# A change to a kernel

A Trainium2 kernel in raw Bass for eight cores. Each change is traced through the code before it is run; then its result is given, and at the end why.

## The inputs

From the reference program:

~~~python
kernel_name = 'mk_sandwich_d1_jaxref_1024_da24b4'
~~~

The reference program's inputs, by name, type and shape, before any split over the cores:

~~~text
L0_attn_input_sequence: float32 [16, 4096, 1024]
L0_attn_steps_raw: float32 [256]
L0_attn_G_raw: float32 [256]
L0_attn_A_raw: float32 [256]
L0_attn_B_mat: float32 [256, 1024, 2]
L0_attn_C_mat: float32 [1024, 256, 2]
L0_attn_D_vec: float32 [1024]
L0_ffn_w1: float32 [4096, 1024]
L0_ffn_b1: float32 [4096]
L0_ffn_w2: float32 [1024, 4096]
L0_ffn_b2: float32 [1024]
~~~

## The kernel

This version passes the check below. Parts that the changes do not touch are left out, as marked.

~~~python
import numpy as np
from contextlib import ExitStack
import concourse.bass as bass
import concourse.mybir as mybir
from concourse.bass_utils import run_bass_kernel_spmd
F32 = mybir.dt.float32
BF16 = mybir.dt.bfloat16
FP8 = mybir.dt.float8e4
AF = mybir.ActivationFunctionType
ALU = mybir.AluOpType
H = 1024
P = 256
HF = 4096
# ... lines 14 to 19 stand in the diff
        self.n = 0
        self.at = {}
        self.final = False
    def did(self, *name):
        self.n += 1
        if name:
            self.at[name] = self.n
        return self.n
# ... lines 28 to 37 left out
def build_program(nc: bass.Bass, L=4096, SEQS=2):
    NCH = L // T
    NU = NCH * SEQS
# ... lines 41 to 48 left out
    d_b1 = nc.dram_tensor("b1", [HF], F32, kind="ExternalInput").ap()
# ... lines 50 to 53 left out
    s_w1 = nc.dram_tensor("scr_w1", [8, 128, 8 * 512], FP8, kind="Internal").ap()
    es = ExitStack()
    with es:
        def sb(name, shape, dt):
            return es.enter_context(nc.sbuf_tensor(name, shape, dt))
        cB = sb("cB", [128, 8 * 512], BF16)
        cC = sb("cC", [128, 4 * H], BF16)
        gab = sb("gab", [128, 4 * T], F32)
        gG = sb("gG", [128, 4 * T], F32)
        drep = sb("drep", [128, H], BF16)
        b2rep = sb("b2rep", [128, H], F32)
        a2rep = sb("a2rep", [128, H], F32)
        b1col = sb("b1col", [128, 32], F32)
        a1col = sb("a1col", [128, 32], F32)
# ... lines 68 to 71 left out
        w1r = [sb(f"w1r{r}", [128, 8 * 512], FP8) for r in range(3)]
        w2r = sb("w2r", [128, 32 * H], FP8)
        gel = sb("gel", [128, 32 * T], BF16)
        XS = sb("xs", [128, NSLOT * H], F32)
# ... lines 76 to 78 left out
        n1fm = sb("n1fm", [128, 8 * T], BF16)
        n2fm = sb("n2fm", [128, 8 * T], BF16)
        n2tm = [sb(f"n2tm{r}", [128, H], BF16) for r in range(2)]
        U = sb("u", [128, 4 * T], F32)
        ys = sb("ys", [128, 4 * T], BF16)
# ... lines 84 to 89 left out
        wst = [sb(f"wst{r}", [128, H], F32) for r in range(3)]
# ... lines 91 to 94 left out
        dlc = [sb(f"dlc{s}", [128, 4], F32) for s in range(SEQS)]
        dls = [sb(f"dls{s}", [128, 4], F32) for s in range(SEQS)]
        pce = sb("pce", [128, 4], F32)
        pse = sb("pse", [128, 4], F32)
        tt1 = sb("tt1", [128, 4], F32)
# ... lines 100 to 105 stand in the diff
        pt = [p.ap().bitcast(BF16) for p in ptf]
        def sem(name):
            return es.enter_context(nc.semaphore(name))
        pe_done = sem("pe_done")
        dve_done = sem("dve_done")
        act_done = sem("act_done")
        gp_done = sem("gp_done")
# ... lines 113 to 119 stand in the diff
        d_st = [sem(f"d_st{r}") for r in range(NSLOT)]
        d_t1 = sem("d_t1")
        d_t3 = [sem(f"d_t3{r}") for r in range(2)]
        E_, V_, A_, G_ = Tally(), Tally(), Tally(), Tally()
        stageF = gel.ap().bitcast(F32)
        bcF = w2r.ap().bitcast(F32)
# ... lines 126 to 146 stand in the diff
        PV = {"steps_raw": 0, "G_raw": 2, "A_raw": 4}
        for k, nme in enumerate(("steps", "S", "r2", "r", "rinv", "alpha", "tau", "cth", "s2th",
# ... lines 149 to 152 left out
        def pvh(nme, h):
            return pv[:, PV[nme] + h:PV[nme] + h + 1]
        def sp_program(e):
            def load_xl(v, i):
                k = 4 * v + i
                if k >= 6:
                    e.wait_ge(act_done, A_["ap", 1, (k - 2) // 4, (k - 2) % 4])
                e.dma_start(out=xl[k % 2][:, :], in_=dram_tile(d_x, v, i)).then_inc(d_xl[k % 2], 16)
            def load_xs(v, m):
                k = 4 * v + m
# ... lines 163 to 169 stand in the diff
                e.wait_ge(dve_done, V_["out", u, m])
                e.dma_start(out=dram_tile(d_out, u, m), in_=slot(u, m)).then_inc(d_st[k], 16)
# ... lines 172 to 178 stand in the diff
                    e.wait_ge(act_done, A_["wabs", back])
                src = (d_w1[j * 128:(j + 1) * 128, :] if j < 32 else
                       d_w2[(j - 32) // 4 * 128:((j - 32) // 4 + 1) * 128, (j % 4) * 1024:(j % 4 + 1) * 1024])
# ... lines 182 to 200 stand in the diff
                e.wait_ge(act_done, A_["ap", 2, v, m])
                if m == 0:
                    e.wait_ge(pe_done, E_["f1", v - 1, 31])
                e.dma_start(out=n2fm.ap().rearrange("q (k j) -> q k j", k=8)[:, :, m * 128:(m + 1) * 128],
                            in_=n2tm[m % 2][:, :], transpose=True).then_inc(d_t3[m % 2], 16)
# ... lines 206 to 208 left out
            e.dma_start(out=pool[0][4:6, 0:128], in_=d_A.rearrange("(h p) -> h p", p=128)).then_inc(d_par, 16)
# ... lines 210 to 270 stand in the diff
                store(u - 1, 2)
# ... lines 272 to 310 left out
        def gp_program(e):
# ... lines 312 to 331 left out
            e.tensor_tensor(pva("rinv"), pva("r2"), mhalf[:, :], ALU.pow).then_inc(gp_done, 1)
            G_.did("rinv")
            for m in range(4):
# ... lines 335 to 367 stand in the diff
                ln(4, u - 1, 3)
# ... lines 369 to 389 left out
        def pe_program(e):
# ... lines 391 to 415 left out
            def pump(n):
                for j in range(wn[0], min(64, wn[0] + n)):
                    e.wait_ge(*staged(j))
                    s = stage(j)
                    for h in range(2):
                        four([s[:, (4 * h + k) * 128:(4 * h + k + 1) * 128] for k in range(4)], "w", j, h)
                wn[0] = min(64, wn[0] + n)
            def t1(v, i):
                e.wait_ge(act_done, A_["ap", 1, v, i])
                eight([n1tm[:, i * H + k * 128:i * H + (k + 1) * 128] for k in range(8)], "t1", v, i)
# ... lines 426 to 435 stand in the diff
                elif v == 1:
                    e.wait_ge(dve_done, V_["mix", 0, b + 2])
                elif v >= 2:
                    e.wait_ge(act_done, A_["gelu", v - 2, 30 + b])
                    if v == 2:
                        e.wait_ge(dve_done, V_["a2rep"])
                for k in range(8):
                    mm = e.matmul(bps(v, b), cB[:, k * 512 + b * 128:k * 512 + (b + 1) * 128],
                                  n1fm[:, k * T:(k + 1) * T], start=(k == 0), stop=(k == 7))
# ... lines 445 to 460 stand in the diff
                                      ys[:, kb * T + m * 128:kb * T + (m + 1) * 128],
                                      cC[:, kb * H + ng * 512:kb * H + (ng + 1) * 512],
                                      start=(kb == 0), stop=(kb == 3))
                mm.then_inc(pe_done, 1)
                E_.did("c", v, m)
            def ffn1(u, hb):
                g = 8 * u + hb // 4
                hbq = hb % 4
                if hbq == 0:
# ... lines 470 to 486 stand in the diff
                for k in range(8):
                    mm = e.matmul(pb[hb % 2][:, :], w[:, k * 512 + hbq * 128:k * 512 + (hbq + 1) * 128],
# ... lines 489 to 494 stand in the diff
                        e.wait_ge(act_done, A_["gelu", u, 29])
                    if m >= 2:
                        e.wait_ge(dve_done, V_["evA", u, m - 2])
                    elif u + 1 < NU:
                        e.wait_ge(dve_done, V_["mix", u + 1, 2 + m])
# ... lines 500 to 503 left out
                for ng in range(2):
                    mm = e.matmul(pcm[m % 2][:, ng * 512:(ng + 1) * 512],
# ... lines 506 to 518 left out
            for ng in range(2):
                mm = e.matmul(pcm[1][:, ng * 512:(ng + 1) * 512], ys[0:1, 1024:1152], ys[0:1, ng * 512:(ng + 1) * 512],
# ... lines 521 to 523 left out
            for ng in range(2):
                mm = e.matmul(pcm[0][:, ng * 512:(ng + 1) * 512], pool[0][0:1, 128:256],
                              XS[0:1, 6 * H + ng * 512:6 * H + (ng + 1) * 512], start=True, stop=True)
            mm.then_inc(pe_done, 1)
# ... lines 528 to 530 left out
            def b_turn(t_, pbk):
                e.wait_ge(act_done, A_["b16", pbk])
# ... lines 533 to 579 stand in the diff
                    if m == 0 and hb == 20:
                        e.wait_ge(dve_done, V_["dia"])
                        e.wait_ge(act_done, A_["gelu", 0, 31])
                        for ng in range(2):
                            mm = e.matmul(pb[ng][:, :], wst[1][:, 0:128], wst[0][:, ng * 512:(ng + 1) * 512],
                                          start=True, stop=True)
                        mm.then_inc(pe_done, 1)
# ... lines 587 to 606 left out
        def act_program(e):
            wn = [0]
            def pump(n):
                for j in range(wn[0], min(64, wn[0] + n)):
# ... lines 611 to 625 stand in the diff
                        e.activation(dst, ptf[BANK.get(("w", j, h), 0)][:, :].rearrange("q (k j) -> q k j", k=4), AF.Sign,
# ... lines 627 to 637 left out
            def t1_out(v, i):
                e.wait_ge(pe_done, E_["t1", v, i])
                e.copy(n1fm.ap().rearrange("q (k j) -> q k j", k=8)[:, :, i * 128:(i + 1) * 128],
                       pt[BANK.get(("t1", v, i), 0)].rearrange("q (k j) -> q k j", k=8)).then_inc(act_done, 1)
                A_.did("evac", "t1", v, i)
            def b_out(k):
                e.wait_ge(pe_done, E_["cB", k])
                e.copy(cB.ap().rearrange("q (k j) -> q k j", k=8)[:, :, k * 128:(k + 1) * 128],
                       pt[BANK.get(("cB", k), 0)].rearrange("q (k j) -> q k j", k=8)).then_inc(act_done, 1)
                A_.did("evac", "cB", k)
# ... lines 648 to 652 left out
            def b_scale(h):
                e.wait_ge(dve_done, V_["fscale"])
                e.wait_ge(d_BC[0], 32)
                e.activation(n2fm[:, h * 2048:(h + 1) * 2048], bcF[:, h * 2048:(h + 1) * 2048], AF.Identity,
                             scale=pvh("fscale", h)).then_inc(act_done, 1)
                A_.did("b16", h)
            def apply(L_, v, m, dst, src):
                k = 4 * (L_ - 1) + m
                e.wait_ge(gp_done, G_["ln", L_, v, m])
                e.activation(dst, src, AF.Identity, scale=rsn[:, 2 * k:2 * k + 1],
                             bias=rsn[:, 2 * k + 1:2 * k + 2]).then_inc(act_done, 1)
                A_.did("ap", L_, v, m)
            def n1(v, i):
                if v >= 1:
                    e.wait_ge(dve_done, V_["mix", v - 1, i])
                apply(1, v, i, n1tm[:, i * H:(i + 1) * H], slot(0, i) if v == 0 else xl[(4 * v + i) % 2][:, :])
            def n2(v, m):
# ... lines 670 to 673 left out
                elif m >= 2:
                    e.wait_ge(pe_done, E_["t3", 0, m - 2])
                elif v == 1:
                    e.wait_ge(pe_done, E_["t3", 0, m + 2])
                apply(2, v, m, n2tm[m % 2][:, :], slot(v, m))
            def mixed(v, m):
# ... lines 680 to 689 stand in the diff
            e.wait_ge(dve_done, V_["pv"])
            e.activation(pva("steps"), pva("steps_raw"), AF.Sigmoid).then_inc(act_done, 1)
            A_.did("sig")
            e.wait_ge(pe_done, E_["drep"])
            e.copy(drep[:, :], pcm[1][:, :]).then_inc(act_done, 1)
            A_.did("drep")
            e.wait_ge(dve_done, V_["tanhin"])
            e.activation(pva("alpha"), pva("tmpb"), AF.Tanh, scale=1.0 / 1.99).then_inc(act_done, 1)
            A_.did("tanh")
            e.wait_ge(pe_done, E_["b2rep"])
            e.copy(b2rep[:, :], pcm[0][:, :]).then_inc(act_done, 1)
# ... lines 701 to 746 stand in the diff
            if NU > 2:
                n1(2, 0)
# ... lines 749 to 797 left out
        def dve_program(e):
            sn = [0]
            M, A, S = ALU.mult, ALU.add, ALU.subtract
            def after(mark):
                e.wait_ge(dve_done, mark)
            def tt(out, in0, in1, op, *name):
                if V_.n:
                    e.wait_ge(dve_done, V_.n)
                e.tensor_tensor(out, in0, in1, op).then_inc(dve_done, 1)
                return V_.did(*name)
            def ts(out, in0, s1, s2, op0, op1, *name):
                if V_.n:
                    e.wait_ge(dve_done, V_.n)
                e.tensor_scalar(out, in0, s1, s2, op0, op1).then_inc(dve_done, 1)
                return V_.did(*name)
            def cp(out, in_, *name):
                if V_.n:
                    e.wait_ge(dve_done, V_.n)
                e.tensor_copy(out, in_).then_inc(dve_done, 1)
                return V_.did(*name)
# ... lines 818 to 832 left out
            def wabs(*js):
                for j in js:
                    e.wait_ge(pe_done, E_["w", j, 1])
                    e.tensor_reduce(a2acc[:, j - 32:j - 31], stage(j), mybir.AxisListType.X, A,
                                    apply_absolute_value=True).then_inc(dve_done, 1)
                    V_.did("wabs", j)
# ... lines 839 to 854 left out
            def stats1(v, i):
                k = 4 * v + i
                if v == 0:
                    e.wait_ge(d_xs[k], 16)
                    stats(1, v, i, slot(0, i))
                else:
                    e.wait_ge(d_xl[k % 2], 16 * (k // 2 - 1))
                    stats(1, v, i, xl[k % 2])
            def n2fm_in(v, m):
                evac(n2fm.ap().rearrange("q (k j) -> q k j", k=8)[:, :, m * 128:(m + 1) * 128], "t3", v, m)
            def dterm(v, i):
                if v == 0:
                    e.wait_ge(pe_done, E_["t1", 0, i])
                elif i == 0:
                    e.wait_ge(d_t1, 64 * v)
                e.tensor_tensor(n1tm[:, i * H:(i + 1) * H], drep[:, :], n1tm[:, i * H:(i + 1) * H], M).then_inc(dve_done, 1)
                V_.did("dt", v, i)
# ... lines 872 to 875 left out
            def umul(v, b):
                e.wait_ge(pe_done, E_["bu", v, b])
                if b >= 2 or v >= 1:
                    after(V_["ys", v if b >= 2 else v - 1, (b + 2) % 4])
                hp = b % 2
                e.tensor_tensor(u1(b), bps(v, b), gab[:, hp * T:(hp + 1) * T], M).then_inc(dve_done, 1)
# ... lines 882 to 887 stand in the diff
                e.tensor_tensor_scan(u1(b), u1(b), u1(b), dlc[s][:, b:b + 1], A, ALU.bypass).then_inc(dve_done, 1)
                V_.did("sc1", v, b)
                after(V_["u", v, b])
                e.tensor_tensor_scan(u2(b), u2(b), u2(b), dls[s][:, b:b + 1], A, ALU.bypass).then_inc(dve_done, 1)
                V_.did("sc2", v, b)
                after(V_["sc1", v, b])
                e.tensor_copy(pce[:, b:b + 1], u1(b)[:, T - 1:T]).then_inc(dve_done, 1)
# ... lines 895 to 908 left out
            def carry(v):
                s = v % SEQS
                tt(tt1[:, :], cAT[:, :], pce[:, :], M)
                tt(tt2[:, :], cST[:, :], pse[:, :], M)
                tt(tt3[:, :], cAT[:, :], pse[:, :], M)
                tt(tt4[:, :], cBT[:, :], pce[:, :], M)
                tt(dlc[s][:, :], tt1[:, :], tt2[:, :], A)
                tt(dls[s][:, :], tt3[:, :], tt4[:, :], S)
            def mix(v, m):
# ... lines 918 to 925 stand in the diff
                    after(V_["out", v - 2, 2 + m])
                elif v >= 1:
                    after(V_["x1", v - 1, (2, 1, 0, 3)[m]])
                e.tensor_tensor(q[:, :], pcm[m % 2][:, :], n1tm[:, m * H:(m + 1) * H], A).then_inc(dve_done, 1)
                after(V_.did("mix", v, m))
                stats(3, v, m, q)
            def x1(v, m):
                k = 4 * v + m
                e.wait_ge(d_xs[k % NSLOT], 16 * (k // NSLOT + 1))
                e.wait_ge(act_done, A_["ap", 3, v, m])
                e.tensor_tensor(slot(v, m), slot(v, m), pool[PIX[m]][:, :], A).then_inc(dve_done, 1)
                after(V_.did("x1", v, m))
                stats(2, v, m, slot(v, m))
# ... lines 939 to 998 left out
            mul("w2cr", "w2cr", "steps")
            mul("w2cr", "w2cr", "rinv")
# ... lines 1001 to 1008 stand in the diff
            big2 = pool[1].ap()
            ms(gab[:, 0:1], 1.0)
            ms(gab[:, T:T + 1], 1.0)
            ms(gab[:, 2 * T:2 * T + 1], 0.0)
            ms(gab[:, 3 * T:3 * T + 1], 0.0)
# ... lines 1014 to 1021 stand in the diff
                t1v = big[:, 0:4 * n].rearrange("q (k h t) -> q k h t", k=2, h=2)
                t2v = big2[:, 0:4 * n].rearrange("q (k h t) -> q k h t", k=2, h=2)
                e.wait_ge(dve_done, V_.n)
                e.tensor_tensor(tt1[:, 0:2], g4[:, 1, :, w_ - 1], pva("ns2"), M).then_inc(dve_done, 1)
# ... lines 1026 to 1029 left out
                e.tensor_tensor(t2v[:, 1, :, :], g4[:, 0, :, 1:1 + n], bw.to_broadcast([128, 2, n]), M).then_inc(dve_done, 1)
                V_.did()
                after(b0)
                e.tensor_tensor(t2v[:, 0, :, :], g4[:, 1, :, 1:1 + n],
                                tt1[:, 0:2].unsqueeze(2).to_broadcast([128, 2, n]), M).then_inc(dve_done, 1)
                V_.did()
# ... lines 1036 to 1054 stand in the diff
            tt(cAT[:, 0:2], tt1[:, 0:2], tt2[:, 0:2], S)
            tt(tt1[:, 0:2], bt, a1, M)
            tt(tt2[:, 0:2], at, b1, M)
            tt(cBT[:, 0:2], tt1[:, 0:2], tt2[:, 0:2], A)
            cp(cAT[:, 2:4], cAT[:, 0:2])
# ... lines 1060 to 1143 stand in the diff
            tt(a2v[:, :, 0], a2v[:, :, 0], a2v[:, :, 1], A)
            ts(a2col[:, :], a2v[:, :, 0], 1.0 / HF, None, M, ALU.bypass)
# ... lines 1146 to 1275 left out
~~~

## The check

Each version is built for the chip and then run in the instruction-level simulator with its race detector on. The run must end, and the outputs must be finite and agree with the reference within bounds. A version can fail by a data race, a semaphore race, a deadlock, NaN or inf, wrong values, a read of memory that it has not written, or a refusal by the build. The simulator fills memory that was never written with NaN and refuses most reads of bytes that still belong to an earlier tile.

## Change 1, to the kernel above

~~~diff
--- before.py
+++ after.py
@@ -14,6 +14,7 @@
 T = 512
 EPS = 1e-5
 NSLOT = 7
+HT = 256
 SCRATCH = 1024
 class Tally:
     def __init__(self):
@@ -100,6 +101,7 @@
         tt2 = sb("tt2", [128, 4], F32)
         tt3 = sb("tt3", [128, 4], F32)
         tt4 = sb("tt4", [128, 4], F32)
+        one = [sb(f"one{k}", [128, 2], F32) for k in range(3)]
         pb = [es.enter_context(nc.psum_tensor(f"pb{r}", [128, 512], F32)) for r in range(2)]
         pcm = [es.enter_context(nc.psum_tensor(f"pc{r}", [128, 1024], F32)) for r in range(2)]
         ptf = [es.enter_context(nc.psum_tensor(f"pt{r}", [128, 512], F32)) for r in range(2)]
@@ -113,7 +115,7 @@
         d_par = sem("d_par")
         d_BC = [sem("d_B"), sem("d_C")]
         d_wst = [sem(f"d_wst{r}") for r in range(12)]
-        d_w1w = [sem(f"d_w1w{r}") for r in range(3)]
+        d_w1w = [sem(f"d_w1w{r}") for r in range(8)]
         d_w1s = [sem(f"d_w1r{r}") for r in range(3)]
         d_xl = [sem(f"d_xl{r}") for r in range(2)]
         d_xs = [sem(f"d_xs{r}") for r in range(NSLOT)]
@@ -126,21 +128,27 @@
         slots8 = XS.ap().bitcast(FP8)
         BANK = {}
         def stage(j):
+            if j < 16:
+                return stageF[:, (j % 8) * H:(j % 8 + 1) * H]
             if j < 32:
-                return stageF[:, (j % 8) * H:(j % 8 + 1) * H]
-            return wst[j % 4][:, :] if j % 4 < 3 else pool[2][:, :]
+                return bcF[:, (j % 8) * H:(j % 8 + 1) * H]
+            return wst[j % 4][:, :] if j % 4 < 3 else XS[:, 6 * H:7 * H]
         def staged(j):
             return (d_wst[j % 8], 16 * (j // 8 + 1)) if j < 32 else (d_wst[8 + j % 4], 16 * ((j - 32) // 4 + 1))
         def turned(p):
-            return slots8[:, (4 + p % 3) * 4 * H:(5 + p % 3) * 4 * H]
+            return w1r[p - 3].ap() if 3 <= p < 6 else slots8[:, (4 + p % 3) * 4 * H:(5 + p % 3) * 4 * H]
         def by_dve(j):
-            return j >= 32 and j % 2 == 0
+            return j >= 40 and j % 2 == 0
         def slot(u, m):
             k = (4 * u + m) % NSLOT
             return XS[:, k * H:(k + 1) * H]
         def dram_tile(d, u, m):
             c, s = u // SEQS, u % SEQS
             return d[s, c * T + m * 128:c * T + (m + 1) * 128, :]
+        def bhalf(b):
+            return pcm[b // 2][:, (b % 2) * 512:(b % 2) * 512 + HT]
+        def fhalf(hb):
+            return pb[hb % 2][:, 0:HT]
         def bps(v, b):
             return pcm[b % 2][:, 0:512] if v == 1 else pb[b % 2][:, :]
         PIX = (0, 1, 0, 2)
@@ -163,7 +171,12 @@
                 if k >= NSLOT:
                     e.wait_ge(d_st[k % NSLOT], 16 * (k // NSLOT))
                 elif k >= 4:
-                    e.wait_ge(d_w1w[k - 4], 16 * len(range(k - 4, 8, 3)))
+                    e.wait_ge(pe_done, E_["f1a", 31])
+                    e.wait_ge(d_w1w[k - 4], 16)
+                    if k < 6:
+                        e.wait_ge(d_w1w[k + 2], 16)
+                    else:
+                        e.wait_ge(act_done, A_["wabs", 63])
                 e.dma_start(out=slot(v, m), in_=dram_tile(d_x, v, m)).then_inc(d_xs[k % NSLOT], 16)
             def store(u, m):
                 k = (4 * u + m) % NSLOT
@@ -172,7 +185,12 @@
             def load_w(j):
                 back = j - 8 if j < 32 else j - 4
                 if j == 35:
-                    e.wait_ge(dve_done, V_["x1", 0, 3])
+                    e.wait_ge(pe_done, E_["f1a", 11])
+                    e.wait_ge(d_w1w[2], 16)
+                elif 16 <= j < 20:
+                    e.wait_ge(act_done, A_["b16", 1])
+                elif 20 <= j < 24:
+                    e.wait_ge(pe_done, E_["cC", 3, 1])
                 elif j >= 36 and by_dve(back):
                     e.wait_ge(dve_done, V_["wabs", back])
                 elif 8 <= j < 32 or j >= 36:
@@ -182,19 +200,22 @@
                 e.dma_start(out=stage(j), in_=src).then_inc(staged(j)[0], 16)
             def keep_w1(p):
                 e.wait_ge(act_done, A_["wsgn", 4 * p + 3, 1])
-                e.dma_start(out=s_w1[p, :, :], in_=turned(p)).then_inc(d_w1w[p % 3], 16)
+                e.dma_start(out=s_w1[p, :, :], in_=turned(p)).then_inc(d_w1w[p], 16)
             def load_w1(n):
                 if n >= 8 * NU:
                     return
                 if n >= 3:
                     e.wait_ge(pe_done, E_["f1", (n - 3) // 8, ((n - 3) % 8) * 4 + 3])
+                if n < 3:
+                    e.wait_ge(pe_done, E_["f1a", 4 * n + 15])
+                    e.wait_ge(d_w1w[n + 3], 16)
                 if n < 8:
-                    e.wait_ge(d_w1w[n % 3], 16 * (n // 3 + 1))
+                    e.wait_ge(d_w1w[n], 16)
                 e.dma_start(out=w1r[n % 3][:, :], in_=s_w1[n % 8, :, :]).then_inc(d_w1s[n % 3], 16)
             def turn1(w, i):
                 e.wait_ge(act_done, A_["ap", 1, w, i])
                 if i == 0:
-                    e.wait_ge(pe_done, E_["bu", w - 1, 3])
+                    e.wait_ge(pe_done, E_["bu", w - 1, 3] if w >= 2 else E_["bu", 0, 1, 3])
                 e.dma_start(out=n1fm.ap().rearrange("q (k j) -> q k j", k=8)[:, :, i * 128:(i + 1) * 128],
                             in_=n1tm[:, i * H:(i + 1) * H], transpose=True).then_inc(d_t1, 16)
             def turn3(v, m):
@@ -210,61 +231,69 @@
             e.dma_start(out=pool[0][32:64, 0:128], in_=d_b1.rearrange("(a p) -> a p", p=128)).then_inc(d_par, 16)
             e.dma_start(out=pool[2][0:1, :], in_=d_D[None, :]).then_inc(d_par, 16)
             e.dma_start(out=XS[0:1, 6 * H:7 * H], in_=d_b2[None, :]).then_inc(d_par, 16)
-            for m in range(4):
-                load_xs(0, m)
+            load_xs(0, 0)
+            load_xs(0, 1)
+            load_w(0)
+            load_w(1)
             for h in range(2):
                 e.dma_start(out=bcF[:, h * 2048:(h + 1) * 2048],
                             in_=d_B[h * 128:(h + 1) * 128, :, :].rearrange("p h t -> p (h t)")).then_inc(d_BC[0], 16)
-            for j in range(8):
+            for j in range(2, 6):
                 load_w(j)
             e.dma_start(out=bcF[:, 4096:8192].rearrange("p (db qt) -> p db qt", db=8),
                         in_=d_C.rearrange("(db p) q t -> p db (q t)", p=128)).then_inc(d_BC[1], 16)
+            load_w(6)
+            load_w(7)
+            load_xs(0, 2)
+            load_xs(0, 3)
             for j in range(8, 32):
                 load_w(j)
                 if j % 4 == 3 and j >= 11:
                     keep_w1((j - 11) // 4)
-                if j >= 27 and j < 30:
-                    load_w1(j - 27)
-            if NU > 1:
-                load_xl(1, 0)
-                load_xl(1, 1)
-            for j in range(32, 64):
-                if j == 35:
-                    keep_w1(6)
+                if j in (20, 21):
+                    load_xl(1, j - 20)
+            load_w(32)
+            load_w(33)
+            load_w(34)
+            keep_w1(6)
+            load_w(35)
+            load_w1(0)
+            keep_w1(7)
+            load_w(36)
+            load_w1(1)
+            load_w(37)
+            load_w1(2)
+            load_w(38)
+            load_w(39)
+            turn1(1, 0)
+            turn1(1, 1)
+            load_xl(1, 2)
+            load_xl(1, 3)
+            load_xs(1, 0)
+            load_xs(1, 1)
+            for j in range(40, 64):
                 load_w(j)
-                if j == 35:
-                    keep_w1(7)
-                if j in (36, 39, 44, 49, 54, 59):
-                    load_w1((36, 39, 44, 49, 54, 59).index(j) + 3)
-                if j == 38 and NU > 1:
-                    load_xl(1, 2)
-                if j == 39 and NU > 1:
-                    load_xl(1, 3)
-                if j in (40, 41, 45, 46) and NU > 1:
-                    turn1(1, (40, 41, 45, 46).index(j))
-                if j in (45, 46, 47) and NU > 1:
-                    load_xs(1, j - 45)
-            for n in (9, 10):
+                if j in (43, 46, 49, 52, 55):
+                    load_w1((43, 46, 49, 52, 55).index(j) + 3)
+                if j in (44, 45):
+                    turn1(1, j - 42)
+            for n in range(8, 11):
                 load_w1(n)
-            if NU > 2:
-                load_xl(2, 0)
-                load_xl(2, 1)
-                load_xl(2, 2)
-                load_xl(2, 3)
-                turn1(2, 0)
-                turn1(2, 1)
-            if NU > 1:
-                turn3(1, 0)
-                turn3(1, 1)
-            if NU > 2:
-                turn1(2, 2)
-                turn1(2, 3)
-            if NU > 1:
-                turn3(1, 2)
+            load_xs(1, 2)
+            load_xl(2, 0)
+            load_xl(2, 1)
+            load_xl(2, 2)
+            load_xl(2, 3)
+            turn1(2, 0)
+            turn1(2, 1)
+            turn3(1, 0)
+            turn3(1, 1)
+            turn1(2, 2)
+            turn1(2, 3)
+            turn3(1, 2)
             store(0, 0)
-            if NU > 1:
-                load_xs(1, 3)
-                turn3(1, 3)
+            load_xs(1, 3)
+            turn3(1, 3)
             store(0, 1)
             for u in range(1, NU):
                 v, w = u + 1, u + 2
@@ -335,33 +364,30 @@
                 ln(1, 0, m)
             ln(3, 0, 0)
             ln(3, 0, 1)
+            ln(2, 0, 0)
+            ln(2, 0, 1)
+            ln(1, 1, 0)
+            ln(1, 1, 1)
             ln(3, 0, 2)
-            ln(2, 0, 0)
             ln(3, 0, 3)
-            ln(2, 0, 1)
             ln(2, 0, 2)
             ln(2, 0, 3)
-            if NU > 1:
-                for i in range(4):
-                    ln(1, 1, i)
-                ln(3, 1, 0)
-                ln(3, 1, 1)
-                ln(2, 1, 0)
-                ln(3, 1, 2)
-                ln(3, 1, 3)
-            if NU > 2:
-                ln(1, 2, 0)
-                ln(1, 2, 1)
-            if NU > 1:
-                ln(2, 1, 1)
-                ln(2, 1, 2)
+            ln(1, 1, 2)
+            ln(1, 1, 3)
+            ln(3, 1, 0)
+            ln(3, 1, 1)
+            ln(2, 1, 0)
+            ln(3, 1, 2)
+            ln(3, 1, 3)
+            ln(1, 2, 0)
+            ln(1, 2, 1)
+            ln(2, 1, 1)
+            ln(2, 1, 2)
             ln(4, 0, 0)
-            if NU > 2:
-                ln(1, 2, 2)
-                ln(1, 2, 3)
+            ln(1, 2, 2)
+            ln(1, 2, 3)
             ln(4, 0, 1)
-            if NU > 1:
-                ln(2, 1, 3)
+            ln(2, 1, 3)
             ln(4, 0, 2)
             for u in range(1, NU):
                 v, w = u + 1, u + 2
@@ -426,10 +452,21 @@
             def t3(v, m):
                 e.wait_ge(act_done, A_["ap", 2, v, m])
                 eight([n2tm[m % 2][:, k * 128:(k + 1) * 128] for k in range(8)], "t3", v, m)
+            def b_half(h, b):
+                if b == 0:
+                    e.wait_ge(act_done, A_["evac", "t1", 0, 2 * h + 1])
+                    e.wait_ge(act_done, A_["evac", "cB", 3])
+                if h == 1 and b % 2 == 0:
+                    e.wait_ge(dve_done, V_["mix", 0, b // 2])
+                elif b == 0:
+                    e.wait_ge(act_done, A_["b2rep"])
+                for k in range(8):
+                    mm = e.matmul(bhalf(b), cB[:, k * 512 + b * 128:k * 512 + (b + 1) * 128],
+                                  n1fm[:, k * T + h * HT:k * T + (h + 1) * HT], start=(k == 0), stop=(k == 7))
+                mm.then_inc(pe_done, 1)
+                E_.did("bu", 0, h, b)
             def b_group(v, b):
-                if b == 0 and v == 0:
-                    e.wait_ge(act_done, A_["evac", "t1", 0, 3])
-                elif b == 0:
+                if b == 0:
                     e.wait_ge(d_t1, 64 * v)
                 if b >= 2:
                     e.wait_ge(dve_done, V_["u", v, b - 2])
@@ -445,16 +482,16 @@
                 mm.then_inc(pe_done, 1)
                 E_.did("bu", v, b)
             def c_tile(v, m):
-                if m == 0:
+                if v == 0:
+                    e.wait_ge(dve_done, V_["ysh", m // 2, 3])
+                elif m == 0:
                     e.wait_ge(dve_done, V_["ys", v, 3])
-                if m >= 2:
+                if v >= 1 and m >= 2:
                     e.wait_ge(dve_done, V_["mix", v, m - 2])
                 elif v >= 2:
                     e.wait_ge(dve_done, V_["evA", v - 2, 2 + m])
                 elif v == 1:
                     e.wait_ge(dve_done, V_["u", 1, 2 + m])
-                else:
-                    e.wait_ge(act_done, A_["b2rep"])
                 for kb in range(4):
                     for ng in range(2):
                         mm = e.matmul(pcm[m % 2][:, ng * 512:(ng + 1) * 512],
@@ -470,17 +507,11 @@
                     e.wait_ge(d_w1s[g % 3], 16 * (g // 3 + 1))
                 if hb >= 2:
                     e.wait_ge(act_done, A_["gelu", u, hb - 2])
-                elif u == 0:
-                    e.wait_ge(dve_done, V_["u", 0, 2 + hb])
                 elif u + 1 < NU:
                     e.wait_ge(dve_done, V_["u", u + 1, 2 + hb])
-                elif u >= 2:
+                else:
                     e.wait_ge(act_done, A_["gelu", u - 1, 30 + hb])
-                else:
-                    e.wait_ge(dve_done, V_["a2rep"])
-                if hb == 0 and u == 0:
-                    e.wait_ge(dve_done, V_["evac", "t3", 0, 3])
-                elif hb == 0:
+                if hb == 0:
                     e.wait_ge(d_t3[0], 32 * u)
                     e.wait_ge(d_t3[1], 32 * u)
                 w = w1r[g % 3]
@@ -489,6 +520,35 @@
                                   n2fm[:, k * T:(k + 1) * T], start=(k == 0), stop=(k == 7))
                 mm.then_inc(pe_done, 1)
                 E_.did("f1", u, hb)
+            def ffn1a(hb):
+                p, hbq = hb // 4, hb % 4
+                e.wait_ge(act_done, A_["wsgn", hb, 1])
+                if hb >= 2:
+                    e.wait_ge(act_done, A_["gelua", hb - 2])
+                if hb == 0:
+                    e.wait_ge(dve_done, V_["evac", "t3", 0, 1])
+                w = turned(p)
+                for k in range(8):
+                    mm = e.matmul(fhalf(hb), w[:, k * 512 + hbq * 128:k * 512 + (hbq + 1) * 128],
+                                  n2fm[:, k * T:k * T + HT], start=(k == 0), stop=(k == 7))
+                mm.then_inc(pe_done, 1)
+                E_.did("f1a", hb)
+            def ffn1b(hb):
+                g, hbq = hb // 4, hb % 4
+                if hbq == 0:
+                    e.wait_ge(d_w1s[g % 3], 16 * (g // 3 + 1))
+                if hb >= 2:
+                    e.wait_ge(act_done, A_["gelu", 0, hb - 2])
+                else:
+                    e.wait_ge(act_done, A_["gelua", 30 + hb])
+                if hb == 0:
+                    e.wait_ge(dve_done, V_["evac", "t3", 0, 3])
+                w = w1r[g % 3]
+                for k in range(8):
+                    mm = e.matmul(fhalf(hb), w[:, k * 512 + hbq * 128:k * 512 + (hbq + 1) * 128],
+                                  n2fm[:, k * T + HT:(k + 1) * T], start=(k == 0), stop=(k == 7))
+                mm.then_inc(pe_done, 1)
+                E_.did("f1", 0, hb)
             def ffn2(u, m, hb):
                 if hb == 0:
                     if m == 0:
@@ -533,47 +593,44 @@
                 eight([bview[:, pbk, hb * 128:(hb + 1) * 128, t_] for hb in range(8)], "cB", t_ * 2 + pbk)
             t1(0, 0)
             t1(0, 1)
-            b_turn(0, 0)
-            b_turn(0, 1)
-            t1(0, 2)
-            t1(0, 3)
-            b_turn(1, 0)
-            b_turn(1, 1)
-            for b in range(2):
-                b_group(0, b)
-            pump(8)
+            pump(2)
+            for k in range(4):
+                b_turn(k // 2, k % 2)
+            for b in range(4):
+                b_half(0, b)
+            pump(4)
             e.wait_ge(d_BC[1], 16)
             for kphi in range(4):
                 for h in range(2):
                     four([cview[:, 4 * h + db, (kphi % 2) * 128:(kphi % 2 + 1) * 128, kphi // 2] for db in range(4)],
                          "cC", kphi, h)
-            pump(2)
-            b_group(0, 2)
-            pump(2)
-            b_group(0, 3)
-            pump(8)
+            pump(6)
             c_tile(0, 0)
             c_tile(0, 1)
-            pump(1)
-            c_tile(0, 2)
-            pump(1)
-            c_tile(0, 3)
             pump(2)
             t3(0, 0)
-            pump(3)
             t3(0, 1)
-            pump(3)
+            pump(2)
+            t1(0, 2)
+            t1(0, 3)
+            for hb in range(32):
+                ffn1a(hb)
+                if hb < 16 or hb % 2 == 0:
+                    pump(1)
+                if hb in (17, 18, 19, 20):
+                    b_half(1, hb - 17)
+                if hb in (29, 31):
+                    c_tile(0, 2 + (29, 31).index(hb))
             t3(0, 2)
-            pump(2)
             t3(0, 3)
             for hb in range(32):
-                ffn1(0, hb)
-                pump(1)
-                if NU > 1:
-                    if hb in (15, 16, 18, 20):
-                        b_group(1, (15, 16, 18, 20).index(hb))
-                    if hb in (27, 28, 30, 31):
-                        c_tile(1, (27, 28, 30, 31).index(hb))
+                ffn1b(hb)
+                if hb % 4 != 3:
+                    pump(1)
+                if hb in (8, 9, 11, 13):
+                    b_group(1, (8, 9, 11, 13).index(hb))
+                if hb in (27, 28, 30, 31):
+                    c_tile(1, (27, 28, 30, 31).index(hb))
             for m in range(4):
                 for hb in range(32):
                     ffn2(0, m, hb)
@@ -611,15 +668,16 @@
                     for h in range(2):
                         if j < 32:
                             p, hbq = j // 4, j % 4
-                            if hbq == 0 and p >= 3 and h == 0:
-                                e.wait_ge(d_w1w[p % 3], 16 * (p // 3))
+                            if hbq == 0 and p >= 6 and h == 0:
+                                e.wait_ge(pe_done, E_["f1a", 4 * p - 21])
+                                e.wait_ge(d_w1w[p - 6], 16)
                             elif j < 12 and hbq == 0 and h == 0:
                                 e.wait_ge(pe_done, E_["b2rep"])
                             dst = turned(p).rearrange("q (k j) -> q k j", k=8)[:, 4 * h:4 * h + 4, hbq * 128:(hbq + 1) * 128]
                         else:
                             db, q = (j - 32) // 4, j % 4
                             if j == 32 and h == 0:
-                                e.wait_ge(pe_done, E_["cC", 3, 1])
+                                e.wait_ge(act_done, A_["wabs", 31])
                             dst = w2r.ap().rearrange("q (b d) -> q b d", b=32)[:, q * 8 + 4 * h:q * 8 + 4 * h + 4,
                                                                              db * 128:(db + 1) * 128]
                         e.wait_ge(pe_done, E_["w", j, h])
@@ -680,10 +738,20 @@
                 apply(3, v, m, pool[PIX[m]][:, :], pool[PIX[m]][:, :])
             def last(u, m):
                 apply(4, u, m, pool[m % 2][:, :], pool[m % 2][:, :])
+            def gelu_half(h, hb):
+                if h == 0:
+                    e.wait_ge(pe_done, E_["f1a", hb])
+                    e.wait_ge(act_done, A_["wabs", max(15, hb)])
+                else:
+                    e.wait_ge(pe_done, E_["f1", 0, hb])
+                e.activation(gel[:, hb * T + h * HT:hb * T + (h + 1) * HT], fhalf(hb), AF.Gelu, bias=b1col[:, hb:hb + 1],
+                             scale=a1col[:, hb:hb + 1]).then_inc(act_done, 1)
+                if h == 0:
+                    A_.did("gelua", hb)
+                else:
+                    A_.did("gelu", 0, hb)
             def gelu(u, hb):
                 e.wait_ge(pe_done, E_["f1", u, hb])
-                if u == 0:
-                    e.wait_ge(act_done, A_["wabs", 24 + hb // 4])
                 e.activation(gel[:, hb * T:(hb + 1) * T], pb[hb % 2][:, :], AF.Gelu, bias=b1col[:, hb:hb + 1],
                              scale=a1col[:, hb:hb + 1]).then_inc(act_done, 1)
                 A_.did("gelu", u, hb)
@@ -701,46 +769,51 @@
             A_.did("b2rep")
             n1(0, 0)
             n1(0, 1)
-            b_scale(0)
             t1_out(0, 0)
             t1_out(0, 1)
+            pump(2)
+            b_scale(0)
             b_scale(1)
-            n1(0, 2)
-            n1(0, 3)
-            b_out(0)
-            b_out(1)
-            t1_out(0, 2)
-            t1_out(0, 3)
-            b_out(2)
-            b_out(3)
-            pump(8)
+            for k in range(4):
+                b_out(k)
+            pump(4)
             for k in range(4):
                 for h in range(2):
                     c_out(k, h)
-            pump(12)
+            pump(6)
             mixed(0, 0)
             pump(1)
             mixed(0, 1)
-            pump(3)
+            pump(1)
+            n2(0, 0)
+            n2(0, 1)
+            pump(2)
+            n1(0, 2)
+            n1(0, 3)
+            t1_out(0, 2)
+            t1_out(0, 3)
+            for hb in range(32):
+                if hb < 16:
+                    pump(1)
+                gelu_half(0, hb)
+                if hb >= 16 and hb % 2 == 0:
+                    pump(1)
+                if hb in (13, 14):
+                    n1(1, hb - 13)
             mixed(0, 2)
-            n2(0, 0)
             mixed(0, 3)
-            n2(0, 1)
-            pump(3)
             n2(0, 2)
-            pump(3)
             n2(0, 3)
-            pump(2)
             for hb in range(32):
-                gelu(0, hb)
-                pump(1)
-                if NU > 1:
-                    if hb in (5, 6, 10, 11):
-                        n1(1, (5, 6, 10, 11).index(hb))
-                    if hb == 29:
-                        mixed(1, 0)
-                    if hb == 31:
-                        mixed(1, 1)
+                gelu_half(1, hb)
+                if hb % 4 != 3:
+                    pump(1)
+                if hb in (1, 2):
+                    n1(1, 1 + hb)
+                if hb == 29:
+                    mixed(1, 0)
+                if hb == 31:
+                    mixed(1, 1)
             if NU > 1:
                 mixed(1, 2)
                 mixed(1, 3)
@@ -882,6 +955,37 @@
                 V_.did("u1", v, b)
                 e.tensor_tensor(u2(b), bps(v, b), gab[:, (2 + hp) * T:(3 + hp) * T], M).then_inc(dve_done, 1)
                 V_.did("u", v, b)
+            def umul_half(h, b):
+                e.wait_ge(pe_done, E_["bu", 0, h, b])
+                if h == 1:
+                    after(V_["ysh", 0, b])
+                hp = b % 2
+                for k in range(2):
+                    e.tensor_tensor(uh(k, b), bhalf(b), gab[:, (2 * k + hp) * T + h * HT:(2 * k + hp) * T + (h + 1) * HT],
+                                    M).then_inc(dve_done, 1)
+                    V_.did("uh", h, b)
+            def uh(k, b):
+                return U[:, (4 * k + b) * HT:(4 * k + b + 1) * HT]
+            def tail_half(h, b):
+                hp = b % 2
+                after(V_["uh", h, b])
+                for k, (d0, pe_) in enumerate(((dlc[0], pce), (dls[0], pse))):
+                    e.tensor_tensor_scan(uh(k, b), uh(k, b), uh(k, b), (pe_ if h else d0)[:, b:b + 1], A,
+                                         ALU.bypass).then_inc(dve_done, 1)
+                    V_.did("sch", k)
+                for k, pe_ in enumerate((pce, pse)):
+                    after(V_["sch", k])
+                    e.tensor_copy(pe_[:, b:b + 1], uh(k, b)[:, HT - 1:HT]).then_inc(dve_done, 1)
+                    V_.did("peh", k)
+                for k in range(2):
+                    after(V_["peh", k])
+                    e.tensor_tensor(uh(k, b), uh(k, b), gG[:, (2 * k + hp) * T + h * HT:(2 * k + hp) * T + (h + 1) * HT],
+                                    M).then_inc(dve_done, 1)
+                    V_.did()
+                after(V_.n)
+                e.tensor_tensor(ys[:, b * T + h * HT:b * T + (h + 1) * HT], uh(0, b), uh(1, b), A).then_inc(dve_done, 1)
+                V_.did("ysh", h, b)
+                V_.at["ys", 0, b] = V_.n
             def tail(v, b):
                 s, hp = v % SEQS, b % 2
                 after(V_["u1", v, b])
@@ -918,8 +1022,6 @@
                 q = pool[PIX[m]]
                 e.wait_ge(pe_done, E_["c", v, m])
                 after(V_["dt", v, m])
-                if v == 1 and m == 3:
-                    e.wait_ge(act_done, A_["wabs", 63])
                 if m == 2:
                     after(V_["x1", v, 0])
                 elif v >= 2 and m < 2:
@@ -1001,8 +1103,6 @@
             mul("ss2", "steps", "s2th")
             ts(pva("ns2"), pva("s2th"), -1.0, None, M, ALU.bypass)
             mul("rc", "rinv", "cth")
-            stats1(0, 2)
-            stats1(0, 3)
             g4 = gab.ap().rearrange("q (k h t) -> q k h t", k=2, h=2)
             e.wait_ge(pe_done, E_["b2rep"])
             big = pool[0].ap()
@@ -1014,8 +1114,7 @@
             tt(g4[:, 0, :, 1], pva("rc"), pva("rc"), ALU.max)
             cp(g4[:, 1, :, 1], pva("rinv"))
             after(V_.n)
-            w_ = 2
-            while w_ < T:
+            def extend(w_):
                 n = min(w_ - 1, T - w_)
                 cw = g4[:, 0, :, w_ - 1:w_]
                 bw = g4[:, 1, :, w_ - 1:w_]
@@ -1036,19 +1135,61 @@
                 after(V_.n)
                 e.tensor_tensor(g4[:, :, :, w_:w_ + n], t1v, t2v, A).then_inc(dve_done, 1)
                 V_.did()
-                w_ = w_ + n
+                return w_ + n
+            tab = gG.ap().rearrange("q (k h t) -> q k h t", k=2, h=2)
             scw = pool[2].ap()
-            for h in range(2):
-                rb = pvh("r", h).to_broadcast([128, T])
-                e.tensor_tensor_scan(scw[:, h * T:(h + 1) * T], rb, rb, pvh("rinv", h), M, ALU.bypass).then_inc(dve_done, 1)
-                V_.did()
-            tab = U.ap().rearrange("q (k h t) -> q k h t", k=2, h=2)
-            for k in range(2):
-                tt(tab[:, k, :, :], g4[:, k, :, :], scw.rearrange("q (h t) -> q h t", h=2), M)
-            for k in range(2):
-                tt(tab[:, k, :, :], tab[:, k, :, :], scw.rearrange("q (h t) -> q h t", h=2), M)
+            scv = scw[:, 0:2 * HT].rearrange("q (h t) -> q h t", h=2)
+            def powers(z):
+                after(V_.n)
+                for h in range(2):
+                    rb = pvh("r", h).to_broadcast([128, HT])
+                    e.tensor_tensor_scan(scw[:, h * HT:(h + 1) * HT], rb, rb, one[2][:, h:h + 1] if z else pvh("rinv", h),
+                                         M, ALU.bypass).then_inc(dve_done, 1)
+                    V_.did()
+                cp(one[2][:, :], scv[:, :, HT - 1])
+                for k in range(2):
+                    tt(tab[:, k, :, z * HT:(z + 1) * HT], g4[:, k, :, z * HT:(z + 1) * HT], scv, M)
+                for k in range(2):
+                    tt(tab[:, k, :, z * HT:(z + 1) * HT], tab[:, k, :, z * HT:(z + 1) * HT], scv, M)
+            def weigh(z):
+                for h in range(2):
+                    Ah = gG[:, h * T + z * HT:h * T + (z + 1) * HT]
+                    Bh = gG[:, (2 + h) * T + z * HT:(2 + h) * T + (z + 1) * HT]
+                    ts(big[:, 0:HT], Ah, pvh("steps", h), None, M, ALU.bypass)
+                    ts(big2[:, 0:HT], Ah, pvh("w2cr", h), None, M, ALU.bypass)
+                    after(V_.n)
+                    e.scalar_tensor_tensor(Ah, Bh, pvh("w2cr", h), big[:, 0:HT], M, A).then_inc(dve_done, 1)
+                    V_.did()
+                    after(V_.n)
+                    e.scalar_tensor_tensor(Bh, Bh, pvh("ss2", h), big2[:, 0:HT], M, S).then_inc(dve_done, 1)
+                    V_.did()
+            w_ = 2
+            while w_ <= HT:
+                w_ = extend(w_)
+            powers(0)
+            cp(one[0][:, :], tab[:, 0, :, 1])
+            cp(one[1][:, :], tab[:, 1, :, 1])
+            weigh(0)
+            e.wait_ge(act_done, A_["drep"])
+            dterm(0, 0)
+            dterm(0, 1)
+            after(V_.n)
+            for b in range(4):
+                umul_half(0, b)
+            for b in range(4):
+                tail_half(0, b)
+            stats1(0, 2)
+            stats1(0, 3)
+            mix(0, 0)
+            mix(0, 1)
+            x1(0, 0)
+            x1(0, 1)
+            extend(w_)
+            n2fm_in(0, 0)
+            n2fm_in(0, 1)
+            powers(1)
             at, bt = tab[:, 0, :, T - 1], tab[:, 1, :, T - 1]
-            a1, b1 = tab[:, 0, :, 1], tab[:, 1, :, 1]
+            a1, b1 = one[0][:, :], one[1][:, :]
             tt(tt1[:, 0:2], at, a1, M)
             tt(tt2[:, 0:2], bt, b1, M)
             tt(tt2[:, 0:2], tt2[:, 0:2], pva("s2th"), M)
@@ -1060,84 +1201,48 @@
             cp(cBT[:, 2:4], cBT[:, 0:2])
             tt(cST[:, 0:2], cBT[:, 0:2], pva("s2th"), M)
             cp(cST[:, 2:4], cST[:, 0:2])
-            for h in range(2):
-                Ah, Bh = tab[:, 0, h, :], tab[:, 1, h, :]
-                G1h, G2h = gG[:, h * T:(h + 1) * T], gG[:, (2 + h) * T:(3 + h) * T]
-                ts(big[:, 0:T], Ah, pvh("steps", h), None, M, ALU.bypass)
-                after(V_.n)
-                e.scalar_tensor_tensor(G1h, Bh, pvh("w2cr", h), big[:, 0:T], M, A).then_inc(dve_done, 1)
-                V_.did()
-                ts(big2[:, 0:T], Ah, pvh("w2cr", h), None, M, ALU.bypass)
-                after(V_.n)
-                e.scalar_tensor_tensor(G2h, Bh, pvh("ss2", h), big2[:, 0:T], M, S).then_inc(dve_done, 1)
-                V_.did()
-            e.wait_ge(act_done, A_["drep"])
-            for i in range(4):
-                dterm(0, i)
+            weigh(1)
+            dterm(0, 2)
+            dterm(0, 3)
             after(V_.n)
-            umul(0, 0)
-            umul(0, 1)
-            tail(0, 0)
-            umul(0, 2)
-            tail(0, 1)
-            umul(0, 3)
-            tail(0, 2)
-            tail(0, 3)
-            mix(0, 0)
-            mix(0, 1)
-            x1(0, 0)
+            for b in range(4):
+                umul_half(1, b)
+                tail_half(1, b)
+            carry(0)
+            stats1(1, 0)
+            stats1(1, 1)
             mix(0, 2)
-            x1(0, 1)
             mix(0, 3)
             x1(0, 2)
             x1(0, 3)
-            carry(0)
-            for m in range(4):
-                n2fm_in(0, m)
-            if NU > 1:
-                stats1(1, 0)
-                stats1(1, 1)
-            wabs(32, 34)
-            if NU > 1:
-                stats1(1, 2)
-            wabs(36)
-            if NU > 1:
-                stats1(1, 3)
-            wabs(38, 40)
-            wabs(42)
-            if NU > 1:
-                for i in range(4):
-                    dterm(1, i)
-                umul(1, 0)
-            wabs(44)
-            if NU > 1:
-                umul(1, 1)
-            wabs(46)
-            if NU > 1:
-                tail(1, 0)
-                umul(1, 2)
-            wabs(48, 50)
-            if NU > 1:
-                tail(1, 1)
-                umul(1, 3)
+            n2fm_in(0, 2)
+            n2fm_in(0, 3)
+            stats1(1, 2)
+            stats1(1, 3)
+            wabs(40, 42)
+            for i in range(4):
+                dterm(1, i)
+            wabs(44, 46)
+            umul(1, 0)
+            umul(1, 1)
+            tail(1, 0)
+            wabs(48)
+            umul(1, 2)
+            tail(1, 1)
+            wabs(50)
+            umul(1, 3)
+            tail(1, 2)
             wabs(52)
-            if NU > 1:
-                tail(1, 2)
-            wabs(54)
-            if NU > 1:
-                tail(1, 3)
-                carry(1)
-            wabs(56, 58)
-            if NU > 1:
-                mix(1, 0)
+            tail(1, 3)
+            carry(1)
+            wabs(54, 56, 58)
+            mix(1, 0)
             wabs(60)
-            if NU > 1:
-                mix(1, 1)
+            mix(1, 1)
             wabs(62)
-            if NU > 1:
-                x1(1, 0)
-                mix(1, 2)
-                mix(1, 3)
+            x1(1, 0)
+            mix(1, 2)
+            mix(1, 3)
             e.wait_ge(act_done, A_["wabs", 63])
             a2v = a2acc.ap().rearrange("q (d c) -> q d c", c=4)
             tt(a2v[:, :, 0:2], a2v[:, :, 0:2], a2v[:, :, 2:4], A)
~~~

### Trace

1. Hunks in order.
 - Constants: `HT = 256`; three new tiles `one[k]` of [128, 2] F32; `d_w1w` grows from 3 to 8 semaphores.
 - Helpers: `stage(j)` moves j = 16..31 to `bcF` (the bytes of `w2r`), and every fourth j ≥ 32 to XS slot 6. `turned(p)` uses `w1r[0..2]` for p = 3..5, else XS slots 4, 5, 6. `by_dve` starts at 40. `bhalf` and `fhalf` are new.
 - SP: new waits in `load_xs`, `load_w`, `load_w1`, `turn1`; new prologue order.
 - GPSIMD: new `ln` order.
 - PE: `b_half`, `ffn1a`, `ffn1b`, changed `c_tile`, new order.
 - ACT: `gelu_half`, new waits in `pump`, new order.
 - DVE: halved scans, `extend`, `powers`, `weigh`, new order.

2. Space. The three `one` tiles hold 24 bytes of data per partition and five more semaphores are taken; nothing else grows.

3. `turned` over XS. Slots 4, 5, 6 hold p = 0, 1, 2 as FP8: 4·H floats' worth of bytes is 4096 bytes, one slot of H F32. p = 6 reuses slot 4 and p = 7 slot 5. In the ACT `pump`, p = 6 waits `E_["f1a", 3]` and `d_w1w[0]`; p = 7 waits `f1a` 7 and `d_w1w[1]`. Block p = 0 is last read by `ffn1a(3)`, p = 1 by `ffn1a(7)`. Those bytes are closed.

4. Slot 6 is p = 2 and then stage 35. `load_w(35)` waits `f1a` 11 and `d_w1w[2]`: both the matmul reader and the store reader. Slot 6 also held b2 in row 0; the p < 3 writes wait `b2rep`. Later `load_xs(1, 2)` is k = 6 and waits `wabs` 63. Stages 35, 39, ..., 63 are odd, so all are ACT's. Closed by that wait.

5. `w1r` rewritten by `load_w1(n)`, n = 0..2: waits `f1a` 4n+15 (15, 19, 23, the last hb of p = 3, 4, 5), then `d_w1w[n+3]` for the store's read, then `d_w1w[n]` for the scratch write. All match. `d_w1w` for 6 and 7 are waited before `load_xs` k = 4, 5 as `d_w1w[k+2]`, and by `load_w1(6)` and `load_w1(7)`.

6. Does SP issue order deadlock? `keep_w1(p)` for p ≤ 5 runs after loads up to j = 31: j = 31 follows `keep_w1(4)`, then `keep_w1(5)` needs `wsgn` 23. ACT's pump counts: 2+4+6 = 12, then 1+1+2 = 16, then one per hb < 16 reaching 32 after hb = 15. `load_w(31)` waits `wabs` 23, which is pump at hb 7. `keep_w1(6)` needs j = 27 (hb 11), `keep_w1(7)` j = 31 (hb 15). `load_w(35)` needs `f1a` 11.
 p = 6 (j = 24) comes at ACT hb 8 and needs `f1a` 3; p = 7 at hb 12 needs `f1a` 7. PE pump counts: 2+4+6+2+2 = 16 before the ffn1a loop, then one after each hb < 16. At ACT hb 8, `w` 24 is issued after `ffn1a(8)`, which needs `wsgn` 8 and `gelua` 6. No cycle.

7. `load_xl(1, 0)` follows `load_w(20)`, `load_xl(1, 1)` follows 21; k = 4, 5 has no buffer wait. `load_xl(1, 2)` waits `ap` 1,1,0, and ACT does `n1(1, 0)` after hb = 13, needing `mix` 0,0. Before that SP waits `turn1(1, 0)`: `ap` 1,1,0 and `E_["bu", 0, 1, 3]`, b_half issued at hb = 20. Does b_half(1, 0) need anything SP issues later? It needs `evac t1 0,3` and `mix 0,0`. Fine. But `n1tm` rows: `n1(1, 0)` overwrites rows of `n1tm` tile 0 after `mix(0, 0)`, its last reader. Good.

8. PE issues `ffn1a(16)`..`(20)` before `turn1`; ACT at hb = 16 pumps j = 32, after 16, 18, ..., 30: eight, j = 32..39. PE pumps at even hb ≥ 16: eight as well. `load_w(38)` and `load_w(39)` are before `turn1(1, 0)`; their back 34, 35 are ACT's `wabs` at hb 20, 22. PE at hb 22 needs `w` 35. Stage 35 waits `f1a` 11. Fine. `load_w1(2)` needs `f1a` 23, `load_w(38)` after it; `w` 38 is pumped at hb 28, `w` 37 at hb 26 and SP loads 37 before `load_w1(2)`; 36 before that needs `wabs` 32. No cycle.

9. `w2r` overwritten: j = 32's signs wait `wabs` 31, the last read of `bcF` staging by ACT; PE's transposes of stage 31 precede through `w`. The loads 16..19 wait `b16` 1 (B read), 20..23 wait `cC` 3,1. B fills floats 0..4095, stages 16..19 exactly; C is 4096..8191, stages 20..23. Loads 24..31 wait `wabs` j−8. Does `wabs` on ACT follow the PE transposes of that stage? `wsgn` waits `w`, in the same pump; its other lines are left out.

10. `gel` aliases `stageF`: floats 0..8191 = 32 KiB = all of `gel`. `gelua` hb writes bytes hb·1024..+512, that is stage hb//4. Stages 8..15 occupy `stageF`, done when `wabs` 15. `max(15, hb)`: for hb 0..15, pump has done j = 16+hb before it, so 15 suffices in issue terms; for hb ≥ 16, `wabs` hb has been issued. At hb = 31, `wabs` 31 exists. No deadlock.

11. PSUM: `b_half(h, b)` puts b = 0, 1 in `pcm[0]`, b = 2, 3 in `pcm[1]`, each in its own bank. First half waits `b2rep`, the last ACT read of `pcm[0]`; `drep` read of `pcm[1]` precedes on ACT. `c_tile(0, 0)` waits `ysh` 0,3: all umuls done. For h = 1, b = 0 waits `mix` 0,0 and b = 2 waits `mix` 0,1: b = 1 and b = 3 follow. `c_tile(0, 2)` waits `ysh` 1,3. Then `b_group(1, b)` uses `pcm[b % 2]` after `mix 0, b+2` for b < 2. Closed.

12. `pb`: `ffn1a(0)` writes `pb[0]` with no bank wait. The earlier uses of `pb` were by `b_group(0, b)` and `umul(0, b)`, now gone. `ffn1b(0)` waits `gelua` 30.

13. DVE order against ACT. DVE: `stats1(0, 2)` and `stats1(0, 3)` follow tail 0; ACT's `n1(0, 2)` follows `n2(0, 1)`. GPSIMD runs `ln(1, 0, 0..3)`, all four first, then `ln(3, 0, 0)`. The statistics precede `mix(0, 0)`, so no cycle. Then `ln(2, 0, 0..1)`, `ln(1, 1, 0..1)`, `ln(3, 0, 2)`: DVE computes `stats1(1, 0..1)` before `mix(0, 2)`. Agreement. Later `ln(2, 0, 2..3)`, `ln(1, 1, 2..3)`: DVE `x1(0, 2..3)`, `n2fm_in`, `stats1(1, 2)`. Agreement.

14. Deadlock question: DVE `n2fm_in(0, 2)` needs PE `t3(0, 2)`, after the whole ffn1a loop, before `stats1(1, 2)`; `load_xl(1, 2)` is not blocked by it. PE's `c_tile(0, 2)` at hb = 29 needs `ysh` 1,3; `dterm(0, 2)` needs `t1` 0,2, done. But `umul_half(1, b)` on DVE interleaves `tail_half(1, b)`, all `b_half` waits satisfied earlier. ACT `mixed(0, 2)` is after hb 31. `load_w(40)` waits `wabs` 36, ACT's. DVE `wabs(40)` follows `stats1(1, 3)`; `load_xl(1, 3)` precedes `load_w(40)` but waits `ap` 1,1,1. ffn1b pumps j = 40.. at 24 hbs: 24 = 64−40.
 SP before `load_w(40)` also has `load_xs(1, 0)`, waiting `f1a` 31. SP then `turn1(1, 2)` after `load_w(44)` needs ACT `n1(1, 2)` after hb 1's pump, j = 41. OK. It also overwrites `n1tm` tile 2, read by `mix(0, 2)`; waited by `n1`.
 `load_w1(3)` after 43 needs `f1` 0,3: by then PE pumps 40, 41, 42. `load_w1(7)` after `load_w(55)` needs `f1` 19, whose preceding pumps are hb 0..18 minus 4, 8, 12, 16's skipped ones: 15, j ≤ 54. Loaded. No cycle.

15. Scan halves. U as uh: index (4k+b)·256, k = 0..1, eight blocks, 2048 floats = U exactly. `umul_half(1, b)` waits `ysh` 0,b. First-half seed is `dlc[0]`, second `pce`, the latter being column T/2−1 of the first-half scan. `pce` is overwritten only after `sch` through the same mark. Then `umul(1, 0)` on U for v = 1 waits `ys` 0, (b+2)%4 = 2; `V_.at["ys", 0, b]` set to the value at second half. `u1(b)`/`u2(b)` layout is left out; `carry(0)`'s `tt` waits `V_.n`, past every half read, which closes it.

16. Tables. `extend` from w = 2: n = w−1: 3, 5, 9, ..., 257. Loop ends at 257 since 257 > 256. Index 256 of table is the second half's; `powers(0)` uses 0..255. `extend(257)` has n = 255 → 512. `t1v = big[:, 0:4n]` = 1020 ≤ 1024. `big` is `pool[0]`, `big2` is `pool[1]`, and these now coincide with live use: `mix(0, 0)` writes `pool[PIX[0]]` = `pool[0]`, `mix(0, 1)` `pool[1]`, `x1(0, 0)` and `x1(0, 1)` read them. `extend(w_)` follows x1 in DVE order; its first op waits `V_.n`, x1 done, and x1 had waited ACT's `ap` 3. Then `weigh(1)` writes `big`; `mix(0, 2)` goes to `pool[0]` with `after(V_["x1", 0, 0])`. Does it wait for weigh's read of `big`? `umul_half`'s preceding `after(V_.n)` and `carry`'s tts close it.

17. `scw` is `pool[2]`, 0..511. `powers(1)` runs before `mix(0, 3)`, ordered the same way. `pool[2]` no longer stages weights, so the dropped `wabs` 63 wait for `mix(1, 3)` is not needed. Seed: `one[2]` holds r-power at index 255 via `cp`, taken before use; second scan writes `scw` after `after(V_.n)`, then `cp` overwrites `one[2]` after waiting both scans. Index 0 seed rinv times r gives 1; index 256 gives r·r^255. Right.

18. `tab` is gG in place. `cp(one[0], tab[:, 0, :, 1])` is before `weigh(0)`; `at` and `bt` at T−1 are read before `weigh(1)`. In `weigh`, `big` and `big2` both take Ah before it is overwritten, and Bh is read by the first op before the second overwrites it, each after `V_.n`. `to_broadcast` and scalar operands keep their former forms. The next h's `ts` waits `V_.n`.
 `umul_half` reads `gab` first half, columns 0..255; `extend` writes columns 257+. Column 256 is already present. Good.

19. `n2fm` aliasing: `b_scale` writes B into `n2fm`, read by `b_turn`; `n2fm_in(0, 0)` waits PE's `t3`, after all `b_turn`s in PE order. `ffn1a` reads n2fm columns 0..255 while `n2fm_in(0, 2)` and `n2fm_in(0, 3)` write 256..511; disjoint. `t1_out(0, 2)` writes n1fm columns 256+ while `b_half(0)` read 0..255. PT bank recycling is by left-out helpers, driven by issue order; ACT and PE orders should be compared: PE c_tile, pump 2, t3, t3, pump 2, t1, t1; ACT pump 1+1, n2, n2, pump 2, t1_out. DVE evacuates t3 after `extend`, needing `ap` 2,0,0 and 2,0,1. Consistent.

20. Forecast: no fault appears on the printed lines. The riskiest new access is the direct matmul read of `turned(p)` beside its reuse, closed by `e.wait_ge(pe_done, E_["f1a", 4 * p - 21])` and the matching `d_w1w` waits. Residual risk lies in left-out bank bookkeeping and the `n1`, `n2` waits.

Verdict before the run: it passes the check (chance of passing: 70 in 100).

### Result

The version failed with a semaphore race.

~~~text
SemaphoreRace: SP (I-18136) increments semaphore 107:d_wst0 from 32 to 48 and is not ordered after PE (I-277)'s wait for it >= 32, which can be met by SP (I-18116) (incremented it to 32) and also by this update: on hardware the wait may pass after either.
~~~

## Trying a fix

`d_wst0` gains 16 from each of `load_w(0)`, `load_w(8)`, `load_w(16)`, `load_w(24)`. SP (I-18116) is load 8 (to 32), SP (I-18136) load 16 (to 48), and PE (I-277) waits for 32 in `pump` at j = 8. Formerly load 16 waited `wabs` 8, hence after that wait. The new branch `elif 16 <= j < 20:` waits only `b16` 1, which ACT reaches after `pump(2)`, so load 16 is ordered after neither PE's wait nor load 8. Loads 17..19 repeat this; loads 20..23 wait `cC` 3,1, which PE reaches after only six pumps, before waiting on j = 12..15. Each needs an order after its predecessor's increment. Waiting on `staged(back)` gives that; restoring `wabs` would also tie these loads to the old stages' readers.

~~~diff
--- before.py
+++ after.py
@@ -189,6 +189,8 @@
                     e.wait_ge(d_w1w[2], 16)
                 elif 16 <= j < 20:
+                    e.wait_ge(*staged(back))
                     e.wait_ge(act_done, A_["b16", 1])
                 elif 20 <= j < 24:
+                    e.wait_ge(*staged(back))
                     e.wait_ge(pe_done, E_["cC", 3, 1])
                 elif j >= 36 and by_dve(back):
~~~

For j = 16..23 `staged(back)` is `d_wst[j - 16]` at 32, so each third increment follows the two that PE's wait counted, which is enough even if PE has not yet waited. SP issued loads 8..15 earlier, so the waits cannot close a cycle. Loads 24..31 keep `wabs`; `d_w1w`, `d_w1s`, `d_xl` and `d_t1` show no like gap. No space is added. The remaining risk is a second fault in left-out bank bookkeeping or `n1`/`n2` waits. Chance of passing: 77 in 100.

The patched version deadlocked.

~~~text
DeadlockException: Deadlock detected!
simulate(): machine quiescent with 5 timeline(s) still parked — deadlock:
  Core 0: PL waits for DVE, DVE waits for PE, PE waits for ACT, ACT waits for PL.
  Core 0: PL is stuck at I-19221 (EventSemaphore, just before kernel.py:348): dve_done (Sem101) is 207 and must be >= 252. DVE I-11826 (TensorTensor, kernel.py:966) would add 1, but comes 2 instructions after I-11824, where DVE is stuck; 1819 more instructions would add to it.
  Core 0: DVE is stuck at I-11824 (EventSemaphore, just before kernel.py:966): pe_done (Sem100) is 106 and must be >= 113. PE I-752 (Matmult, kernel.py:441) would add 1, but comes 4 instructions after I-748, where PE is stuck; 786 more instructions would add to it.
[cut]
~~~

### A second try, on top of the first

The semaphore race is gone; a deadlock that it hid now shows. DVE I-11824 and the second wait before I-11826 fit `umul_half(1, 0)`, the half with `after(V_["ysh", 0, b])`, which needs `bu` 0,1,0. PE issues that `b_half` after `ffn1a(17)`. PL's 252 is 45 past 207: 36 for four halves, 6 for `carry(0)`, likely 3 for `stats1(1, 0)`, so PL is likely in `ln(1, 1, 0)`. The message is cut before ACT's place; likely it is `n1(1, 0)`, issued after hb 13, without which `gelua` 15 and `ffn1a(17)` never come. The new DVE order, with `stats1(1, 0)` after `carry(0)`, closes the cycle; `stats1(1, 1)` with `n1(1, 1)` repeats it. Both statistics must precede `umul_half(1, 0)`; delaying ACT's `n1` would give up the early normalisation.

~~~diff
--- before.py
+++ after.py
@@ -1207,4 +1207,6 @@
             dterm(0, 2)
             dterm(0, 3)
+            stats1(1, 0)
+            stats1(1, 1)
             after(V_.n)
             for b in range(4):
@@ -1212,6 +1214,4 @@
                 tail_half(1, b)
             carry(0)
-            stats1(1, 0)
-            stats1(1, 1)
             mix(0, 2)
             mix(0, 3)
~~~

The moved statistics need `load_xl(1, 0)` and `load_xl(1, 1)`, issued after loads 20 and 21, which wait on nothing from the second half. Their place among all statistics stays: after `x1(0, 1)`, before `mix(0, 2)`, as GPSIMD's `ln` order asks. ACT can then pass hb 13 and 14, and PE reaches `b_half(1, 0)`. No count or space total grows. The later order of `ffn1b`, `wabs` and `mix` recounts without a cycle; races or wrong values past the old stop remain possible. Chance of passing: 77 in 100.

The patched version passed the check.

The run confirms that waiting on `staged(back)` and moving the two statistics cure both faults; the patched version was not run on a chip. Try 2's three increments for `stats1` and the places of PL and ACT were guesses at left-out or cut lines, and no number in the pass checks them. SP now holds loads 16..23, and everything issued behind them, until the load eight earlier has landed, which gives up that overlap.

## Why change 1 failed

The first rule concerns counters. An increment that a wait did not count is safe when it is ordered after the wait, or after the increments that the wait counted. The DMA page of the Trainium skill gives the ground: one semaphore per in-flight slot. A chip could be harmed too: the page reports a wait satisfied by a later DMA's early engine increments while earlier data was still stale. Before the change, the `A_["wabs", back]` branch protected these loads.

The second rule concerns order: each engine takes its stream in program order, so whatever a consumer needs must be issued before any wait that depends on that consumer. Before the change, `stats1(1, 0)` came after `n2fm_in`, whose `t3` PE issued ahead of the `ffn1` loop, and all of `b_group(0, b)` came before that loop as well. Nothing DVE waited for there needed ACT's `n1(1, 0)`.

The trace in hindsight. Step 9 missed the race: "The loads 16..19 wait `b16` 1 (B read), 20..23 wait `cC` 3,1." The waits are stated correctly, but they were tested only as guards on the bytes of `w2r`. That the removed `wabs` j−8 wait also guarded the shared counter was never asked. Three printed places show it: `staged` with `d_wst[j % 8]`, the new `elif 16 <= j < 20` branch, and `keep_w1((j - 11) // 4)`, which reaches only `wsgn` 7 before j = 16. Step 6 walked this SP order, but only for cycles.

The deadlock went past steps 13 and 14. Step 7 had placed `n1(1, 0)` after hb 13, yet for unit 1's first two statistics step 13 compared only their order with the order of `ln`. Step 14 then said of `umul_half(1, b)`: "all `b_half` waits satisfied earlier". Those `b_half` calls come after `ffn1a(17)` to `ffn1a(20)`, which need ACT to pass hb 13 and 14. Step 20's "no fault appears on the printed lines" is therefore false.

Step 14 also misstates the hbs without a pump: up to hb 18 they are 3, 7, 11 and 15, not 4, 8, 12 and 16. Its range j ≤ 54 stands. Step 3 names the wrong unit: a block is 4·H FP8 elements, which is 4096 bytes, while 4·H floats would be 16384.

To carry over. When a DMA load moves to a new buffer and its old reuse wait is replaced, check that its increment is still ordered after the earlier wait on that counter, or after the increments that wait counted. If it is not, add such a wait or give the new buffer its own semaphore. When streams are reordered, follow each wait across all engines: matching orders between two of them do not exclude a cycle through a third.
